# Moving the second-bank output evacuation from VectorE to ScalarE, with the semaphores and waits re-arranged around it

A Trainium2 kernel in raw Bass, reviewed for correctness before it was run.

## The reference

~~~python
import numpy as np
import jax
import jax.numpy as jnp
def _softmax(x, axis=-1):
    return jax.nn.softmax(x, axis=axis)
def _gelu(x):
    return jax.nn.gelu(x, approximate=True)
def _silu(x):
    return jax.nn.silu(x)
def _sigmoid(x):
    return jax.nn.sigmoid(x)
def _layernorm(x, axis=-1, eps=1e-05):
    m = jnp.mean(x, axis=axis, keepdims=True)
    v = jnp.var(x, axis=axis, keepdims=True)
    return (x - m) / jnp.sqrt(v + eps)
def _scatter_add(tgt, idx, src, axis=0):
    return tgt.at[idx].add(src)
def _segment_sum(src, seg, n):
    return jax.ops.segment_sum(src, seg, n)
kernel_name = 'mk_cond_resid_d2_seqx_r4_1a746b'
def setup_inputs(seed: int=0):
    np.random.seed(seed)
    _w = jnp.asarray
    def _rec_inputs():
        import jax
        import jax.numpy as jnp
        _rk = jax.random.key(seed)
        x = -7.109e-05 + 0.9999 * jax.random.normal(jax.random.fold_in(_rk, 1), (32, 64, 512), jnp.float32)
        _lenS = 64 - jax.random.randint(jax.random.fold_in(_rk, 7), (32,), 0, max(1, 64 // 4) + 1, jnp.int32)
        _lenS2 = 64 - jax.random.randint(jax.random.fold_in(_rk, 8), (32,), 0, max(1, 64 // 4) + 1, jnp.int32)
        itok_B_1_198 = jax.random.randint(jax.random.fold_in(_rk, 11), (32,), 1, 199, jnp.int32)
        itok_B_0_6 = jax.random.randint(jax.random.fold_in(_rk, 12), (32,), 0, 7, jnp.int32)
        return (x, itok_B_1_198, itok_B_0_6)
    x, itok_B_1_198, itok_B_0_6 = _rec_inputs()
    def _L0_cond_setup():
        import jax, jax.numpy as jnp
        import numpy as np
        B, C, T = (128, 64, 512)
        S, D = (200, 64)
        key = jax.random.key(seed)
        k1, k2, k3 = jax.random.split(key, 3)
        x = jax.random.normal(k1, (B, C, T), dtype=jnp.float32)
        conditions = jax.random.randint(k2, (B,), 0, S, dtype=jnp.int64)
        weights = jax.random.normal(k3, (S, C, D), dtype=jnp.float32) / jnp.sqrt(jnp.float32(C))
        return {'x': x, 'conditions': conditions, 'weights': weights}
    _L0_cond_all = _L0_cond_setup()
    _L0_cond_in = {k: v for k, v in _L0_cond_all.items() if k in ('weights',)}
    del _L0_cond_all
    def _L1_cond_setup():
        import jax, jax.numpy as jnp
        import numpy as np
        B, T, D_IN, D_OUT = (16, 512, 512, 512)
        N_ADAPTERS, RANK = (8, 16)
        key = jax.random.key(seed)
        k_x, k_w, k_a, k_b, k_s, k_idx = jax.random.split(key, 6)
        x = jax.random.normal(k_x, (B, T, D_IN), dtype=jnp.float32)
        W = jax.random.normal(k_w, (D_OUT, D_IN), dtype=jnp.float32) * (1.0 / np.sqrt(D_IN))
        A = jax.random.normal(k_a, (N_ADAPTERS, RANK, D_IN), dtype=jnp.float32) * 0.02
        Bm = jax.random.normal(k_b, (N_ADAPTERS, D_OUT, RANK), dtype=jnp.float32) * 0.02
        scalings = jnp.ones((N_ADAPTERS,), dtype=jnp.float32)
        adapter_idx = jax.random.randint(k_idx, (B,), 0, N_ADAPTERS, dtype=jnp.int32)
        return {'x': x, 'W': W, 'A': A, 'Bm': Bm, 'scalings': scalings, 'adapter_idx': adapter_idx}
    _L1_cond_all = _L1_cond_setup()
    _L1_cond_in = {k: v for k, v in _L1_cond_all.items() if k in ('W', 'A', 'Bm', 'scalings')}
    del _L1_cond_all
    return {'x': x, 'itok_B_1_198': itok_B_1_198, 'itok_B_0_6': itok_B_0_6, 'L0_cond_weights': _L0_cond_in['weights'], 'L1_cond_W': _L1_cond_in['W'], 'L1_cond_A': _L1_cond_in['A'], 'L1_cond_Bm': _L1_cond_in['Bm'], 'L1_cond_scalings': _L1_cond_in['scalings']}
def reference(x, itok_B_1_198, itok_B_0_6, L0_cond_weights, L1_cond_W, L1_cond_A, L1_cond_Bm, L1_cond_scalings):
    import jax
    import jax.numpy as jnp
    def _L0_cond_ref(x, conditions, weights):
        import jax, jax.numpy as jnp
        import numpy as np
        B, C, T = (128, 64, 512)
        S, D = (200, 64)
        w = weights[conditions]
        return jnp.einsum('bct,bcd->bdt', x, w)
    def _L1_cond_ref(x, W, A, Bm, scalings, adapter_idx):
        import jax, jax.numpy as jnp
        import numpy as np
        B, T, D_IN, D_OUT = (16, 512, 512, 512)
        N_ADAPTERS, RANK = (8, 16)
        H = jnp.einsum('btd,od->bto', x, W)
        A_b = A[adapter_idx]
        B_b = Bm[adapter_idx]
        s_b = scalings[adapter_idx]
        xa = jnp.einsum('btd,brd->btr', x, A_b)
        delta = jnp.einsum('btr,bor->bto', xa, B_b)
        delta = jax.lax.stop_gradient(delta * s_b[:, None, None])
        return H + delta
    x = x + _L0_cond_ref(x, itok_B_1_198, L0_cond_weights)
    x = x + _L1_cond_ref(x, L1_cond_W, L1_cond_A, L1_cond_Bm, L1_cond_scalings, itok_B_0_6)
    return x
_drawn_inputs = setup_inputs
def setup_inputs(seed=0):
    import zlib
    import numpy as np
    out = dict(_drawn_inputs(seed))
    spreads = {'L1_cond_scalings': (1.0, 0.2)}
    factors = {}
    for name, (base, spread) in spreads.items():
        noise = np.random.default_rng([zlib.crc32(name.encode()), seed]).standard_normal(out[name].shape)
        drawn = base * np.exp(spread * noise) if base else spread * noise
        out[name] = jnp.asarray(drawn.astype(out[name].dtype))
    for name, factor in factors.items():
        out[name] = (out[name] * factor).astype(out[name].dtype)
    return out
~~~

## The kernel before

This version passed the check below.

~~~python
from contextlib import ExitStack
import concourse.bass as bass
from concourse import mybir
def adapted_residual_kernel(nc, x, indices, w0, w_t, a_t, b_t, scalings, b_parts, out):
    fp32 = mybir.dt.float32
    fp32r = mybir.dt.float32r
    int32 = mybir.dt.int32
    ALU = mybir.AluOpType
    ACT = mybir.ActivationFunctionType
    ds = bass.ds
    SAMPLES, C, T = x.shape
    P = 128
    PER = P // C
    TILES = SAMPLES // PER
    PAIRS = TILES // 2
    K = T // P
    ADAPTERS, RANK, OUT = b_t.shape
    AC = PER * RANK
    ROW = AC + OUT + AC
    HALF = (OUT + AC) // 2
    BLOCK = 32
    GROUPS = 4
    BANK = 512
    TURN = 6
    WARM_UP = 18
    FIRST = (AC, 0)
    OUT0 = (HALF, HALF - AC)
    SKIP0 = (0, AC)
    LOW_RANK_AT = ((1, HALF - AC), (0, 0))
    ctx = ExitStack()
    with ctx:
        def sb(name, shape, dt):
            return ctx.enter_context(nc.sbuf_tensor(name, shape, dt))
        def ps(name, shape):
            return ctx.enter_context(nc.psum_tensor(name, shape, fp32))
        def sem(name):
            return ctx.enter_context(nc.semaphore(name))
        index_sb = sb("index_sb", [1, 2, SAMPLES], int32)
        x_sb = sb("x_sb", [P, 2, T], fp32)
        w0_sb = sb("w0_sb", [P, 2, P], fp32)
        ident = sb("ident", [P, P], fp32)
        w_raw = sb("w_raw", [P, K, OUT], fp32)
        moving = sb("moving", [P, 2, K, ROW], fp32r)
        a_raw = sb("a_raw", [P, ADAPTERS, K * RANK], fp32)
        a_table = sb("a_table", [P, ADAPTERS, 2, K * RANK], fp32r)
        b_first = sb("b_first", [P, 2, OUT], fp32)
        b_first_high = sb("b_first_high", [P, 2, OUT], fp32r)
        scales = sb("scales", [P, ADAPTERS], fp32)
        scale_first = sb("scale_first", [P, 2], fp32)
        scale_low = sb("scale_low", [P, 2], fp32)
        scale_sb = sb("scale_sb", [P, 1], fp32)
        b_raw = sb("b_raw", [P, OUT], fp32)
        b_split = sb("b_split", [P, 2, OUT], fp32r)
        b_table = sb("b_table", [C, ADAPTERS, OUT], fp32)
        b_stack = sb("b_stack", [P, 2, OUT], fp32r)
        y_high = sb("y_high", [P, 2, K * P], fp32r)
        y_low = sb("y_low", [P, 2, K * P], fp32r)
        warm = sb("warm", [1, 2], fp32)
        low_rows = sb("low_rows", [P, 1], fp32)
        odd_rows = sb("odd_rows", [P, 1], fp32)
        low_rank = sb("low_rank", [P, P], fp32)
        low_rank_high = sb("low_rank_high", [P, P], fp32r)
        low_rank_t = sb("low_rank_t", [P, 2, P], fp32r)
        out_sb = sb("out_sb", [P, TILES, OUT], fp32)
        y_ps = [ps(f"y_ps{i}", [P, K * P]) for i in range(2)]
        acc_ps = [[ps(f"acc_ps{i}_{j}", [P, BANK]) for j in range(2)] for i in range(2)]
        start_ps = ps("start_ps", [P, K // 2 * P])
        index_loaded = sem("index_loaded")
        first_x_loaded = sem("first_x_loaded")
        tile_loaded = [sem("even_tile_loaded"), sem("odd_tile_loaded")]
        w_loaded = [sem(f"w_loaded{j}") for j in range(2)]
        a_loaded = sem("a_loaded")
        b_loaded = sem("b_loaded")
        w0_cleared = sem("w0_cleared")
        ident_step = sem("ident_step")
        ident_ready = sem("ident_ready")
        warm_ready = sem("warm_ready")
        turned_cleared = sem("turned_cleared")
        odd_rows_ready = sem("odd_rows_ready")
        turned = sem("turned")
        w_diag = sem("w_diag")
        w_high_ready = sem("w_high_ready")
        w_low_ready = sem("w_low_ready")
        a_high_ready = sem("a_high_ready")
        a_ready = sem("a_ready")
        b_high_ready = sem("b_high_ready")
        b_low_ready = sem("b_low_ready")
        b_part_stored = [sem("b_high_stored"), sem("b_low_stored")]
        b_table_loaded = sem("b_table_loaded")
        scales_loaded = sem("scales_loaded")
        b_first_loaded = [sem("b_first_loaded0"), sem("b_first_loaded1")]
        low_rows_ready = sem("low_rows_ready")
        scale_first_ready = sem("scale_first_ready")
        b_first_high_ready = sem("b_first_high_ready")
        w0_ready = sem("w0_ready")
        a_cols_ready = sem("a_cols_ready")
        b_stack_ready = sem("b_stack_ready")
        last_bank0_done = sem("last_bank0_done")
        y_done = sem("y_done")
        y_half_done = sem("y_half_done")
        y_high_ready = sem("y_high_ready")
        y_half_high_ready = sem("y_half_high_ready")
        y_half_low_ready = sem("y_half_low_ready")
        y_low_ready = sem("y_low_ready")
        main_done = sem("main_done")
        low_rank_done = sem("low_rank_done")
        split_high = sem("split_high")
        low_rank_ready = sem("low_rank_ready")
        acc_done = sem("acc_done")
        out0_ready = sem("out0_ready")
        out1_ready = sem("out1_ready")
        stored = sem("stored")
        LOADED = 16 * (1 + PER)
        block = ctx.enter_context(nc.Block())
        def read_indices(eng, kind, t, count, tiles=1):
            _, values = nc.values_load_multi_w_load_instructions(
                index_sb[0:1, kind, ds(PER * t, PER * tiles)], engines=(eng.engine,), min_val=0, max_val=count - 1)
            return values
        def load_x(eng, t, odd):
            eng.dma_start(x_sb[:, odd, :], x[ds(PER * t, PER), :, :].rearrange("s c l -> (s c) l"),
                          ).then_inc(tile_loaded[odd], 16)
        @block.sync
        def _(sync):
            sync.dma_start(index_sb[:], indices.rearrange("(a i) n -> a i n", a=1)).then_inc(index_loaded, 16)
            def w0_of(t, tiles=1):
                return read_indices(sync, 0, t, w0.shape[0], tiles)
            def load_w0(which, odd):
                for s in range(PER):
                    sync.dma_start(w0_sb[s * C:(s + 1) * C, odd, s * C:(s + 1) * C],
                                   w0[ds(which[s], 1), :, :].rearrange("a c d -> (a c) d"),
                                   ).then_inc(tile_loaded[odd], 16)
            sync.wait_ge(index_loaded, 16)
            sync.wait_ge(w0_cleared, 1)
            load_w0(w0_of(0), 0)
            sync.dma_start(x_sb[:, 0, :], x[0:PER].rearrange("s c l -> (s c) l")).then_inc(first_x_loaded, 16)
            load_w0(w0_of(1), 1)
            sync.dma_start(b_raw[:], b_t.rearrange("a r n -> (a r) n")).then_inc(b_loaded, 16)
            which = w0_of(2)
            sync.wait_ge(y_done, 1)
            load_x(sync, 2, 0)
            load_w0(which, 0)
            which = w0_of(3)
            sync.wait_ge(y_done, 2)
            load_x(sync, 3, 1)
            load_w0(which, 1)
            def load_table(part):
                sync.wait_ge(b_part_stored[part], 16)
                for g in (2 * part, 2 * part + 1):
                    sync.dma_start(b_table[g * RANK:(g + 1) * RANK, :, :], b_parts[part].rearrange("a r n -> r a n"),
                                   ).then_inc(b_table_loaded, 16)
            load_table(0)
            sync.wait_ge(y_done, 3)
            load_x(sync, 4, 0)
            which = w0_of(4)
            load_table(1)
            load_w0(which, 0)
            sync.wait_ge(y_done, 4)
            load_x(sync, 5, 1)
            load_w0(w0_of(5), 1)
            with sync.Fori(3, PAIRS) as n:
                for odd in range(2):
                    sync.wait_ge(y_done, 2 * n + odd - 1)
                    load_x(sync, 2 * n + odd, odd)
                    load_w0(w0_of(2 * n + odd), odd)
            last, odd = TILES - 1, 1
            sync.wait_ge(out1_ready, TILES)
            sync.dma_start(out[PER * last:, :, OUT0[odd]:].rearrange("s c l -> (s c) l"),
                           out_sb[:, last, OUT0[odd]:]).then_inc(stored, 16)
        @block.gpsimd
        def _(pool):
            nc.gpsimd.memset(ident[:], 0.0).then_inc(ident_step, 1)
            nc.gpsimd.memset(w0_sb[:], 0.0).then_inc(w0_cleared, 1)
            pool.wait_ge(ident_step, 1)
            nc.gpsimd.affine_select(out=ident[:], in_=ident[:], compare_op=ALU.not_equal, fill=1.0,
                                    base=0, pattern=[[-1, P]], channel_multiplier=1).then_inc(ident_ready, 1)
            pool.wait_ge(ident_ready, 1)
            def add_identity(turn, odd):
                pool.wait_ge(tile_loaded[odd], LOADED * (turn + 1) - (0 if odd else 16))
                nc.gpsimd.tensor_tensor(out=w0_sb[:, odd, :], in0=w0_sb[:, odd, :], in1=ident[:],
                                        op=ALU.add).then_inc(w0_ready, 1)
            def adapters_of(t):
                return read_indices(pool, 1, t, ADAPTERS)
            def take_a(which, t, odd, first=False):
                at = 0 if odd else AC + OUT
                if not first:
                    pool.wait_ge(main_done, t - 1)
                for s in range(PER):
                    dst = moving[:, :, :, at + s * RANK:at + (s + 1) * RANK].rearrange("p h k r -> p (h k) r")
                    src = a_table[:, ds(which[s], 1), :, :].rearrange("p a h (k r) -> p (a h k) r", k=K)
                    nc.gpsimd.tensor_copy(dst, src.bitcast(fp32)).then_inc(a_cols_ready, 1)
            def first_scales():
                pool.wait_ge(scales_loaded, 16)
                pool.wait_ge(a_cols_ready, 2)
                for t in range(2):
                    for s in range(PER):
                        nc.gpsimd.tensor_copy(scale_first[s * C:(s + 1) * C, t:t + 1],
                                              scales[s * C:(s + 1) * C, ds(first[t][s], 1)],
                                              ).then_inc(scale_first_ready, 1)
                pool.wait_ge(scale_first_ready, 2 * PER)
                pool.wait_ge(low_rows_ready, 1 + PER)
                nc.gpsimd.tensor_tensor(out=scale_low[:], in0=scale_first[:], in1=low_rows[:].to_broadcast([P, 2]),
                                        op=ALU.mult).then_inc(scale_first_ready, 1)
            pool.wait_ge(index_loaded, 16)
            first = read_indices(pool, 1, 0, ADAPTERS, 2)
            first = [first[0:PER], first[PER:]]
            def load_first_b(t, s):
                pool.dma_start(b_first[s * C:(s + 1) * C, t, :],
                               b_t[ds(first[t][s], 1), :, :].to_broadcast([GROUPS, RANK, OUT]),
                               ).then_inc(b_first_loaded[t], 16)
            pool.wait_ge(w_loaded[0], 16)
            load_first_b(0, 0)
            load_first_b(0, 1)
            add_identity(0, 0)
            pool.wait_ge(a_ready, 1)
            take_a(first[0], 0, 0, first=True)
            load_first_b(1, 0)
            first_scales()
            add_identity(0, 1)
            load_first_b(1, 1)
            take_a(first[1], 1, 1, first=True)
            with pool.Fori(1, PAIRS) as n:
                add_identity(n, 0)
                take_a(adapters_of(2 * n), 2 * n, 0)
                add_identity(n, 1)
                take_a(adapters_of(2 * n + 1), 2 * n + 1, 1)
        @block.scalar
        def _(act):
            def load_w(j):
                act.dma_start(w_raw[:, 2 * j:2 * j + 2, :],
                              w_t[2 * j * P:2 * (j + 1) * P, :].rearrange("(k p) n -> p k n", p=P),
                              ).then_inc(w_loaded[j], 16)
            load_w(0)
            act.dma_start(a_raw[:], a_t).then_inc(a_loaded, 16)
            load_w(1)
            act.wait_ge(warm_ready, 1)
            nc.scalar.activation(warm[0:1, 1:2], warm[0:1, 0:1], ACT.Copy)
            def high_of_y(t, odd):
                act.wait_ge(y_done, t + 1)
                nc.scalar.activation(y_high[:, odd, :], y_ps[odd][:], ACT.Copy).then_inc(y_high_ready, 1)
            def copy_bank0(t, odd):
                act.wait_ge(acc_done, t + 1)
                nc.scalar.activation(
                    out_sb[:, ds(t, 1), 0:OUT0[odd]].rearrange("p a n -> p (a n)"),
                    acc_ps[odd][0][:, SKIP0[odd]:SKIP0[odd] + OUT0[odd]], ACT.Copy).then_inc(out0_ready, 1)
            def store(t):
                act.wait_ge(out1_ready, t + 1)
                act.wait_ge(out0_ready, t + 1)
                act.dma_start(out[ds(PER * t, PER), :, :].rearrange("(a s) c l -> (s c) a l", a=1),
                              out_sb[:, ds(t, 1), :]).then_inc(stored, 16)
            for k in range(K):
                act.wait_ge(w_diag, k + 1)
                nc.scalar.activation(moving[:, 0, k, AC:AC + OUT], w_raw[:, k, :], ACT.Copy).then_inc(w_high_ready, 1)
                if k == 1:
                    load_x(act, 1, 1)
                    act.dma_start(scales[:], scalings.rearrange("(a n) -> a n", a=1).to_broadcast([P, ADAPTERS]),
                                  ).then_inc(scales_loaded, 16)
                    act.dma_start(scale_sb[:], scalings.rearrange("(a n) -> a n", n=1).to_broadcast([ADAPTERS, RANK]),
                                  ).then_inc(b_loaded, 16)
            act.wait_ge(y_half_done, 1)
            nc.scalar.activation(y_high[:, 0, 0:K // 2 * P], start_ps[:],
                                 ACT.Copy).then_inc(y_half_high_ready, 1)
            act.wait_ge(y_done, 1)
            nc.scalar.activation(y_high[:, 0, K // 2 * P:], y_ps[0][:, K // 2 * P:],
                                 ACT.Copy).then_inc(y_high_ready, 1)
            def high_of_b(t):
                act.wait_ge(b_first_loaded[t], 16 * PER)
                nc.scalar.activation(b_first_high[:, t, :], b_first[:, t, :], ACT.Copy,
                                     scale=scale_low[:, t:t + 1]).then_inc(b_first_high_ready, 1)
            def store_b(part):
                act.dma_start(b_parts[part].rearrange("a r n -> (a r) n"),
                              b_split[:, part, :].bitcast(fp32)).then_inc(b_part_stored[part], 16)
            act.wait_ge(scale_first_ready, 2 * PER + 1)
            high_of_b(0)
            act.wait_ge(b_loaded, 16 * 2)
            nc.scalar.activation(b_split[:, 0, :], b_raw[:], ACT.Copy, scale=scale_sb[:, 0:1]).then_inc(b_high_ready, 1)
            act.wait_ge(b_high_ready, 1)
            store_b(0)
            high_of_y(1, 1)
            act.wait_ge(b_low_ready, 1)
            store_b(1)
            high_of_b(1)
            high_of_y(2, 0)
            copy_bank0(0, 0)
            high_of_y(3, 1)
            copy_bank0(1, 1)
            with act.Fori(1, PAIRS - 1) as n:
                high_of_y(2 * n + 2, 0)
                store(2 * n - 2)
                copy_bank0(2 * n, 0)
                high_of_y(2 * n + 3, 1)
                store(2 * n - 1)
                copy_bank0(2 * n + 1, 1)
            store(TILES - 4)
            store(TILES - 3)
            copy_bank0(TILES - 2, 0)
            store(TILES - 2)
            last, odd = TILES - 1, 1
            act.wait_ge(last_bank0_done, 1)
            nc.scalar.activation(out_sb[:, last, 0:OUT0[odd]],
                                 acc_ps[odd][0][:, SKIP0[odd]:SKIP0[odd] + OUT0[odd]],
                                 ACT.Copy).then_inc(out0_ready, 1)
            act.wait_ge(out0_ready, TILES)
            act.dma_start(out[PER * last:, :, 0:OUT0[odd]].rearrange("s c l -> (s c) l"),
                          out_sb[:, last, 0:OUT0[odd]]).then_inc(stored, 16)
            act.wait_ge(stored, 16 * (TILES + 1))
        @block.vector
        def _(dve):
            nc.vector.memset(warm[:], 0.0).then_inc(warm_ready, 1)
            nc.vector.memset(low_rank[:], 0.0).then_inc(turned_cleared, 1)
            nc.vector.memset(low_rows[:], 0.0).then_inc(low_rows_ready, 1)
            dve.wait_ge(low_rows_ready, 1)
            for s in range(PER):
                nc.vector.memset(low_rows[s * C + C // 2:(s + 1) * C, :], 1.0).then_inc(low_rows_ready, 1)
            def low_of_y(t, odd):
                dve.wait_ge(y_high_ready, t + 1)
                nc.vector.tensor_tensor(out=y_low[:, odd, :], in0=y_ps[odd][:],
                                        in1=y_high[:, odd, :].bitcast(fp32),
                                        op=ALU.subtract).then_inc(y_low_ready, 1)
            def low_rank_part(t, odd, meanwhile=None):
                bank, at = LOW_RANK_AT[odd]
                dve.wait_ge(low_rank_done, t + 1)
                for rows in range(P // BLOCK):
                    s = rows * BLOCK // C
                    own = acc_ps[odd][bank][rows * BLOCK:(rows + 1) * BLOCK, at + s * RANK:at + (s + 1) * RANK]
                    twice = own.rearrange("p (h r) -> p h r", h=1).to_broadcast([BLOCK, 2, RANK])
                    for pair in range(2):
                        to = s * C + pair * BLOCK
                        block = low_rank[to:to + BLOCK, rows * BLOCK:(rows + 1) * BLOCK]
                        nc.vector.transpose(block.rearrange("p (h r) -> p h r", h=2), twice).then_inc(turned, 1)
                which = meanwhile and meanwhile()
                dve.wait_ge(turned, 2 * (P // BLOCK) * (t + 1))
                nc.vector.tensor_scalar(low_rank_high[:], low_rank[:], odd_rows[:, 0:1], None,
                                        ALU.mult).then_inc(split_high, 1)
                dve.wait_ge(split_high, t + 1)
                nc.vector.tensor_tensor(out=low_rank_t[:, odd, :], in0=low_rank[:], in1=low_rank_high[:].bitcast(fp32),
                                        op=ALU.subtract).then_inc(low_rank_ready, 1)
                return which
            def copy_bank1(t, odd):
                dve.wait_ge(acc_done, t + 1)
                nc.vector.tensor_copy(out_sb[:, ds(t, 1), OUT0[odd]:OUT].rearrange("p a n -> p (a n)"),
                                      acc_ps[odd][1][:, 0:OUT - OUT0[odd]]).then_inc(out1_ready, 1)
            def adapters_of(t):
                return read_indices(dve, 1, t, ADAPTERS)
            def take_b(which, odd):
                for s in range(PER):
                    nc.vector.tensor_copy(b_stack[s * C:(s + 1) * C, odd, :],
                                          b_table[:, ds(which[s], 1), :].rearrange("p a n -> p (a n)"),
                                          ).then_inc(b_stack_ready, 1)
            def make_b(t):
                dve.wait_ge(scale_first_ready, 2 * PER)
                dve.wait_ge(b_first_high_ready, t + 1)
                nc.vector.scalar_tensor_tensor(out=b_stack[:, t, :], in0=b_first[:, t, :],
                                               scalar=scale_first[:, t:t + 1],
                                               in1=b_first_high[:, t, :].bitcast(fp32),
                                               op0=ALU.mult, op1=ALU.subtract).then_inc(b_stack_ready, PER)
            def low_of_w(k):
                dve.wait_ge(w_high_ready, k + 1)
                nc.vector.tensor_tensor(out=moving[:, 1, k, AC:AC + OUT], in0=w_raw[:, k, :],
                                        in1=moving[:, 0, k, AC:AC + OUT].bitcast(fp32),
                                        op=ALU.subtract).then_inc(w_low_ready, 1)
            def add_diagonal(k):
                dve.wait_ge(w_loaded[k // 2], 16)
                diag = w_raw[:, k, k * P:(k + 1) * P]
                nc.vector.tensor_tensor(out=diag, in0=diag, in1=ident[:], op=ALU.add).then_inc(w_diag, 1)
            dve.wait_ge(ident_ready, 1)
            dve.wait_ge(index_loaded, 16)
            first = [adapters_of(0), adapters_of(1)]
            nc.vector.tensor_reduce(odd_rows[:], ident[:].rearrange("p (q h r) -> p h q r", h=2, r=RANK)[:, 1],
                                    mybir.AxisListType.XY, ALU.add).then_inc(odd_rows_ready, 1)
            add_diagonal(0)
            add_diagonal(1)
            dve.wait_ge(a_loaded, 16)
            nc.vector.tensor_copy(a_table[:, :, 0, :], a_raw[:]).then_inc(a_high_ready, 1)
            dve.wait_ge(a_high_ready, 1)
            nc.vector.tensor_tensor(out=a_table[:, :, 1, :], in0=a_raw[:],
                                    in1=a_table[:, :, 0, :].bitcast(fp32),
                                    op=ALU.subtract).then_inc(a_ready, 1)
            low_of_w(0)
            add_diagonal(2)
            add_diagonal(3)
            low_of_w(1)
            low_of_w(2)
            low_of_w(3)
            dve.wait_ge(y_half_high_ready, 1)
            nc.vector.tensor_tensor(out=y_low[:, 0, 0:K // 2 * P], in0=start_ps[:],
                                    in1=y_high[:, 0, 0:K // 2 * P].bitcast(fp32),
                                    op=ALU.subtract).then_inc(y_half_low_ready, 1)
            dve.wait_ge(y_high_ready, 1)
            nc.vector.tensor_tensor(out=y_low[:, 0, K // 2 * P:], in0=y_ps[0][:, K // 2 * P:],
                                    in1=y_high[:, 0, K // 2 * P:].bitcast(fp32),
                                    op=ALU.subtract).then_inc(y_low_ready, 1)
            dve.wait_ge(turned_cleared, 1)
            dve.wait_ge(odd_rows_ready, 1)
            make_b(0)
            low_rank_part(0, 0)
            dve.wait_ge(b_high_ready, 1)
            nc.vector.scalar_tensor_tensor(out=b_split[:, 1, :], in0=b_raw[:], scalar=scale_sb[:, 0:1],
                                           in1=b_split[:, 0, :].bitcast(fp32),
                                           op0=ALU.mult, op1=ALU.subtract).then_inc(b_low_ready, 1)
            low_of_y(1, 1)
            first.append(adapters_of(2))
            copy_bank1(0, 0)
            low_of_y(2, 0)
            low_rank_part(1, 1)
            make_b(1)
            first.append(adapters_of(3))
            copy_bank1(1, 1)
            low_of_y(3, 1)
            low_rank_part(2, 0)
            dve.wait_ge(b_table_loaded, 16 * GROUPS)
            take_b(first[2], 0)
            which = adapters_of(4)
            copy_bank1(2, 0)
            low_of_y(4, 0)
            take_b(first[3], 1)
            low_rank_part(3, 1)
            take_b(which, 0)
            which = adapters_of(5)
            copy_bank1(3, 1)
            low_of_y(5, 1)
            take_b(which, 1)
            def tile(t, odd):
                which = low_rank_part(t, odd, lambda: adapters_of(t + 2))
                copy_bank1(t, odd)
                low_of_y(t + 2, odd)
                take_b(which, odd)
            with dve.Fori(2, PAIRS - 1) as n:
                tile(2 * n, 0)
                tile(2 * n + 1, 1)
            low_rank_part(TILES - 2, 0)
            dve.wait_ge(low_rank_ready, TILES - 1)
            low_rank_part(TILES - 1, 1)
            copy_bank1(TILES - 2, 0)
            copy_bank1(TILES - 1, 1)
        @block.tensor
        def _(pe):
            def layer0(t, odd, halves=False):
                pe.wait_ge(w0_ready, t + 1)
                for k in range(K):
                    y_bank = start_ps if halves and k < K // 2 else y_ps[odd]
                    last = nc.tensor.matmul(y_bank[:, k * P:(k + 1) * P],
                                            x_sb[:, odd, k * P:(k + 1) * P], w0_sb[:, odd, :],
                                            start=True, stop=True)
                    if halves and k == K // 2 - 1:
                        last.then_inc(y_half_done, 1)
                last.then_inc(y_done, 1)
            def main_bank(t, odd, bank, started, between={}):
                at = FIRST[odd] + bank * HALF
                for n, (y, part) in enumerate(((y_high, 0), (y_high, 1), (y_low, 0))):
                    if n == 2:
                        if not started and t == 0:
                            pe.wait_ge(y_half_low_ready, 1)
                        pe.wait_ge(y_low_ready, t + 1)
                    for k in range(K):
                        if not started and t == 0 and n == 0 and k == K // 2:
                            pe.wait_ge(y_high_ready, 1)
                        if not started and t == 0 and n < 2:
                            pe.wait_ge((w_high_ready, w_low_ready)[n], k + 1)
                        if (n, k) in between:
                            between[n, k]()
                        ins = nc.tensor.matmul(acc_ps[odd][bank][:, 0:HALF], y[:, odd, k * P:(k + 1) * P],
                                               moving[:, part, k, at:at + HALF],
                                               start=(n == 0 and k == 0), stop=(n == 2 and k == K - 1))
                return ins
            def delta_bank0(t, odd):
                pe.wait_ge(low_rank_ready, t + 1)
                pe.wait_ge(b_stack_ready, PER * (t + 1))
                return nc.tensor.matmul(acc_ps[odd][0][:, SKIP0[odd]:SKIP0[odd] + OUT0[odd]],
                                        low_rank_t[:, odd, :], b_stack[:, odd, 0:OUT0[odd]],
                                        start=False, stop=True, skip_group_check=True)
            def delta_bank1(t, odd):
                nc.tensor.matmul(acc_ps[odd][1][:, 0:OUT - OUT0[odd]], low_rank_t[:, odd, :],
                                 b_stack[:, odd, OUT0[odd]:OUT], start=False, stop=True,
                                 skip_group_check=True).then_inc(acc_done, 1)
            def delta(t, odd):
                delta_bank0(t, odd)
                delta_bank1(t, odd)
            def layer1(t, odd, started=True, between={}):
                if not started and t == 0:
                    pe.wait_ge(y_half_high_ready, 1)
                else:
                    pe.wait_ge(y_high_ready, t + 1)
                pe.wait_ge(a_cols_ready, PER * (t + 1))
                if started:
                    pe.wait_ge(out0_ready, t - 1)
                    pe.wait_ge(out1_ready, t - 1)
                with_a = LOW_RANK_AT[odd][0]
                main_bank(t, odd, with_a, started).then_inc(low_rank_done, 1)
                main_bank(t, odd, 1 - with_a, True, between).then_inc(main_done, 1)
            def tile(t, odd):
                layer1(t, odd)
                layer0(t + 2, odd)
                delta(t, odd)
            pe.wait_ge(ident_ready, 1)
            for _ in range(WARM_UP):
                nc.tensor.matmul(start_ps[:, 0:P], ident[:], ident[:], start=True, stop=True)
            pe.wait_ge(first_x_loaded, 16)
            layer0(0, 0, halves=True)
            layer1(0, 0, started=False, between={(0, 0): lambda: layer0(1, 1)})
            layer0(2, 0)
            delta(0, 0)
            layer1(1, 1, started=False)
            layer0(3, 1)
            delta(1, 1)
            with pe.Fori(2, TILES - 2, TURN) as first:
                for j in range(TURN):
                    tile(first + j, j % 2)
            last = TILES - 1
            layer1(last - 1, 0)
            layer1(last, 1, between={
                (1, 0): lambda: delta(last - 1, 0)})
            delta_bank0(last, 1).then_inc(last_bank0_done, 1)
            delta_bank1(last, 1)
def kernel(x, itok_B_1_198, itok_B_0_6, L0_cond_weights, L1_cond_W, L1_cond_A, L1_cond_Bm, L1_cond_scalings):
    import numpy as np
    import concourse.bacc as bacc
    from concourse import mybir as mb
    from concourse.bass_utils import run_bass_kernel_spmd
    n_adapters, rank, d_in = L1_cond_A.shape
    P = 128
    K = d_in // P
    arrays = {
        "x": np.asarray(x),
        "indices": np.stack([np.asarray(itok_B_1_198), np.asarray(itok_B_0_6)]),
        "w0": np.asarray(L0_cond_weights),
        "w_t": np.asarray(L1_cond_W).T,
        "a_t": np.asarray(L1_cond_A).reshape(n_adapters, rank, K, P).transpose(3, 0, 2, 1).reshape(P, n_adapters, K * rank),
        "b_t": np.asarray(L1_cond_Bm).transpose(0, 2, 1),
        "scalings": np.asarray(L1_cond_scalings),
    }
    arrays = {name: np.ascontiguousarray(a) for name, a in arrays.items()}
    nc = bacc.Bacc("TRN2", target_bir_lowering=False, num_devices=1)
    args = [nc.dram_tensor(name, a.shape, mb.dt.from_np(a.dtype), kind="ExternalInput").ap()
            for name, a in arrays.items()]
    args.append(nc.dram_tensor("b_parts", (2,) + arrays["b_t"].shape, mb.dt.float32, kind="Internal").ap())
    args.append(nc.dram_tensor("out", arrays["x"].shape, mb.dt.float32, kind="ExternalOutput").ap())
    adapted_residual_kernel(nc, *args)
    result = run_bass_kernel_spmd(nc, [arrays], core_ids=[0])
    return result.results[0]["out"]
~~~

## The change

Each tile's result sits in two PSUM banks; ScalarE copied bank 0 and VectorE copied bank 1. VectorE carries the residual split, the low-rank transposes and the adapter-matrix copies, so this version gives both bank copies to ScalarE for every tile but the last. `take_b` gets its own wait on `acc_done`, to protect `b_stack` now that VectorE no longer waits there for a copy. The last tile's bank 1 stays on VectorE under a new semaphore, `last_out1_ready`, so the final two copies and stores run side by side.

~~~diff
--- before.py
+++ after.py
@@ -95,8 +95,9 @@
         w0_ready = sem("w0_ready")
         a_cols_ready = sem("a_cols_ready")
         b_stack_ready = sem("b_stack_ready")
         last_bank0_done = sem("last_bank0_done")
+        last_out1_ready = sem("last_out1_ready")
         y_done = sem("y_done")
         y_half_done = sem("y_half_done")
         y_high_ready = sem("y_high_ready")
         y_half_high_ready = sem("y_half_high_ready")
@@ -162,9 +163,9 @@
                     sync.wait_ge(y_done, 2 * n + odd - 1)
                     load_x(sync, 2 * n + odd, odd)
                     load_w0(w0_of(2 * n + odd), odd)
             last, odd = TILES - 1, 1
-            sync.wait_ge(out1_ready, TILES)
+            sync.wait_ge(last_out1_ready, 1)
             sync.dma_start(out[PER * last:, :, OUT0[odd]:].rearrange("s c l -> (s c) l"),
                            out_sb[:, last, OUT0[odd]:]).then_inc(stored, 16)
         @block.gpsimd
         def _(pool):
@@ -241,11 +242,15 @@
                 act.wait_ge(acc_done, t + 1)
                 nc.scalar.activation(
                     out_sb[:, ds(t, 1), 0:OUT0[odd]].rearrange("p a n -> p (a n)"),
                     acc_ps[odd][0][:, SKIP0[odd]:SKIP0[odd] + OUT0[odd]], ACT.Copy).then_inc(out0_ready, 1)
+            def copy_bank1(t, odd):
+                nc.scalar.activation(
+                    out_sb[:, ds(t, 1), OUT0[odd]:OUT].rearrange("p a n -> p (a n)"),
+                    acc_ps[odd][1][:, 0:OUT - OUT0[odd]], ACT.Copy).then_inc(out1_ready, 1)
             def store(t):
+                act.wait_ge(out0_ready, t + 1)
                 act.wait_ge(out1_ready, t + 1)
-                act.wait_ge(out0_ready, t + 1)
                 act.dma_start(out[ds(PER * t, PER), :, :].rearrange("(a s) c l -> (s c) a l", a=1),
                               out_sb[:, ds(t, 1), :]).then_inc(stored, 16)
             for k in range(K):
                 act.wait_ge(w_diag, k + 1)
@@ -280,20 +285,25 @@
             store_b(1)
             high_of_b(1)
             high_of_y(2, 0)
             copy_bank0(0, 0)
+            copy_bank1(0, 0)
             high_of_y(3, 1)
             copy_bank0(1, 1)
+            copy_bank1(1, 1)
             with act.Fori(1, PAIRS - 1) as n:
                 high_of_y(2 * n + 2, 0)
                 store(2 * n - 2)
                 copy_bank0(2 * n, 0)
+                copy_bank1(2 * n, 0)
                 high_of_y(2 * n + 3, 1)
                 store(2 * n - 1)
                 copy_bank0(2 * n + 1, 1)
+                copy_bank1(2 * n + 1, 1)
             store(TILES - 4)
             store(TILES - 3)
             copy_bank0(TILES - 2, 0)
+            copy_bank1(TILES - 2, 0)
             store(TILES - 2)
             last, odd = TILES - 1, 1
             act.wait_ge(last_bank0_done, 1)
             nc.scalar.activation(out_sb[:, last, 0:OUT0[odd]],
@@ -334,15 +344,12 @@
                 dve.wait_ge(split_high, t + 1)
                 nc.vector.tensor_tensor(out=low_rank_t[:, odd, :], in0=low_rank[:], in1=low_rank_high[:].bitcast(fp32),
                                         op=ALU.subtract).then_inc(low_rank_ready, 1)
                 return which
-            def copy_bank1(t, odd):
-                dve.wait_ge(acc_done, t + 1)
-                nc.vector.tensor_copy(out_sb[:, ds(t, 1), OUT0[odd]:OUT].rearrange("p a n -> p (a n)"),
-                                      acc_ps[odd][1][:, 0:OUT - OUT0[odd]]).then_inc(out1_ready, 1)
             def adapters_of(t):
                 return read_indices(dve, 1, t, ADAPTERS)
-            def take_b(which, odd):
+            def take_b(which, t, odd):
+                dve.wait_ge(acc_done, t - 1)
                 for s in range(PER):
                     nc.vector.tensor_copy(b_stack[s * C:(s + 1) * C, odd, :],
                                           b_table[:, ds(which[s], 1), :].rearrange("p a n -> p (a n)"),
                                           ).then_inc(b_stack_ready, 1)
@@ -398,41 +405,38 @@
                                            in1=b_split[:, 0, :].bitcast(fp32),
                                            op0=ALU.mult, op1=ALU.subtract).then_inc(b_low_ready, 1)
             low_of_y(1, 1)
             first.append(adapters_of(2))
-            copy_bank1(0, 0)
             low_of_y(2, 0)
             low_rank_part(1, 1)
             make_b(1)
             first.append(adapters_of(3))
-            copy_bank1(1, 1)
             low_of_y(3, 1)
             low_rank_part(2, 0)
             dve.wait_ge(b_table_loaded, 16 * GROUPS)
-            take_b(first[2], 0)
+            take_b(first[2], 2, 0)
             which = adapters_of(4)
-            copy_bank1(2, 0)
             low_of_y(4, 0)
-            take_b(first[3], 1)
+            take_b(first[3], 3, 1)
             low_rank_part(3, 1)
-            take_b(which, 0)
+            take_b(which, 4, 0)
             which = adapters_of(5)
-            copy_bank1(3, 1)
             low_of_y(5, 1)
-            take_b(which, 1)
+            take_b(which, 5, 1)
             def tile(t, odd):
                 which = low_rank_part(t, odd, lambda: adapters_of(t + 2))
-                copy_bank1(t, odd)
                 low_of_y(t + 2, odd)
-                take_b(which, odd)
+                take_b(which, t + 2, odd)
             with dve.Fori(2, PAIRS - 1) as n:
                 tile(2 * n, 0)
                 tile(2 * n + 1, 1)
             low_rank_part(TILES - 2, 0)
             dve.wait_ge(low_rank_ready, TILES - 1)
             low_rank_part(TILES - 1, 1)
-            copy_bank1(TILES - 2, 0)
-            copy_bank1(TILES - 1, 1)
+            last, odd = TILES - 1, 1
+            dve.wait_ge(acc_done, TILES)
+            nc.vector.tensor_copy(out_sb[:, last, OUT0[odd]:OUT],
+                                  acc_ps[odd][1][:, 0:OUT - OUT0[odd]]).then_inc(last_out1_ready, 1)
         @block.tensor
         def _(pe):
             def layer0(t, odd, halves=False):
                 pe.wait_ge(w0_ready, t + 1)
~~~

## The check

The check is the build for the chip, then a run in the instruction-level simulator with its race detector on. The run must end, and the outputs must be finite and agree with the reference within bounds. The ways it can end:

A. it passes
B. a data race: two accesses to the same memory (SBUF, PSUM or DRAM) that nothing orders, a PSUM bank conflict among them
C. a semaphore race: a wait that different increments can meet, or an increment or clear that is not ordered with a wait and can change what the wait sees
D. deadlock or hang: instructions wait on each other for ever, whether the build finds the cycle, the simulator stops, or the run times out
E. NaN or inf turns up in an output or on the way
F. wrong values: finite, but they differ from the reference by more than the check allows
G. a read of memory that was never written or still holds another tile's data, or an access out of bounds
H. the build refuses the kernel: no space, an operand or instruction that the hardware rules do not allow, or a check of the builder such as low-precision accumulation
I. the chip stops the program with an error

## The review, before the run

Sizes: TILES = 16, PER = 2, PAIRS = 8, HALF = 272, OUT0 = (272, 240). The removed VectorE `copy_bank1(t)` did more than copy. Its `acc_done` wait could also have ordered later VectorE writes, so each of those is checked.

**`b_stack` reuse (highest risk).** `delta(t-2)` on TensorE reads `b_stack[:, odd]`, and `take_b(..., t, odd)` overwrites it. The new `dve.wait_ge(acc_done, t - 1)` is right, because `delta(t-2)` makes the (t-1)th increment. The straight-line calls wait for 1, 2, 3 and 4 for tiles 2 to 5; the loop passes `t + 2`, giving 5 to 14. Every caller has the new argument.

**`low_rank` and `low_rank_high` scratch.** These are single buffers. `low_rank_part(t+1)` overwrites what the closing subtract of `low_rank_part(t)` reads. Some pairs, such as tiles 0/1 and 1/2, no longer have an `acc_done` wait of their own between them.
- The chain survives. The subtract increments `low_rank_ready`, and `delta_bank0(t)` waits for t+1. `layer1(t+1)` follows on TensorE and raises `low_rank_done` to t+2, which the next `low_rank_part` awaits.
- The exception is tile 15, whose first bank precedes `delta(14)`. The retained `dve.wait_ge(low_rank_ready, TILES - 1)` covers it.

**`y_low` reuse.** `low_of_y(t+2)` can now run before `delta(t)`. It waits on `y_high_ready`, which follows `y_done` t+3. That comes from `layer0(t+2)`, issued after all of `layer1(t)`, the last reader. The Trainium skill's "TensorE: Matmul & The Clock Gate" says matmuls complete in program order.

**PSUM banks.**
- The Trainium skill's "PSUM — Partial Sum Buffer" makes even two engines' reads of one bank and quadrant a collision.
- ScalarE's `copy_bank1(t)` has no wait of its own, but `copy_bank0(t)` directly before it on the same queue waits `acc_done` t+1. That implies the transposes of tile t have ended.
- TensorE rewrites the pair only after `out0_ready` and `out1_ready` reach t-1 in `layer1`. VectorE's next transposes follow that write.
- While VectorE transposes tile t, ScalarE may copy tile t-1, which is in the other `acc_ps` pair.
- The `y_ps` accesses keep their TensorE, ScalarE, VectorE order.

**Transposes against bank reuse.** TensorE used to learn that tile t-2's transposes were over partly through VectorE's `out1_ready`. It still learns it from `low_rank_ready` in `delta(t-2)`.

**Counts.**
- `out1_ready`: ScalarE copies tiles 0 and 1, then 2 to 13 in six trips, then 14, making 15. The largest wait is 15, in `store(14)`; TensorE needs at most 14.
- `out0_ready` still reaches 16, and so does `acc_done`: 2 + 12 + 2.
- `last_out1_ready`: one increment and one wait.
- `stored`: 15 full stores plus two halves gives 17 × 16, matching `16 * (TILES + 1)`.

**Deadlock.** ScalarE runs `high_of_y(t+2)`, `store(t-2)`, then both copies of t. TensorE runs `layer1(t)`, `layer0(t+2)`, `delta(t)`. `layer1(t)` needs copies only from t-2, and `high_of_y(t+2)` needs only `layer0(t+2)`. VectorE's `take_b(t+2)` waits for `delta(t)`, whose inputs VectorE produced earlier. The preamble steps through: `low_of_y(4)` needs `layer0(4)`, before `delta(2)`; `low_rank_part(3)` needs `delta(2)`, whose `take_b` is earlier.

**Last tile.** VectorE waits `acc_done` 16 and copies 272 columns to `out_sb[:, 15, 240:512]`. ScalarE writes 0:240 from the other bank. SyncE stores only after `last_out1_ready`.

**Shapes, numerics and build.** Slices match the old ones: 240 columns even, 272 odd. Both paths are fp32 copies. The ScalarE form already exists in `copy_bank0`, and one more semaphore takes the kernel to about 50. `out_sb` has a slot per tile, so stores in flight are never overwritten.

Least trust: the implicit ordering of the `low_rank` scratch between tiles, now through TensorE in the preamble. It closes.

A 93%, B 3%, C 1%, D 1%, E 0.3%, F 0.7%, G 0.3%, H 0.5%, I 0.2%

Forecast: A.

## The result

The version passed the check.

## An earlier try

An earlier version of this change failed with a semaphore race:

~~~text
SemaphoreRace: DVE (I-1171) increments semaphore 147:out1_ready from 15 to 16 and is not ordered after Activation (I-720)'s wait for it >= 15, which can be met by Activation (I-717) (incremented it to 15) and also by this update: on hardware the wait may pass after either.
~~~

From that version to this one:

~~~diff
--- before.py
+++ after.py
@@ -96,6 +96,7 @@
         a_cols_ready = sem("a_cols_ready")
         b_stack_ready = sem("b_stack_ready")
         last_bank0_done = sem("last_bank0_done")
+        last_out1_ready = sem("last_out1_ready")
         y_done = sem("y_done")
         y_half_done = sem("y_half_done")
         y_high_ready = sem("y_high_ready")
@@ -163,7 +164,7 @@
                     load_x(sync, 2 * n + odd, odd)
                     load_w0(w0_of(2 * n + odd), odd)
             last, odd = TILES - 1, 1
-            sync.wait_ge(out1_ready, TILES)
+            sync.wait_ge(last_out1_ready, 1)
             sync.dma_start(out[PER * last:, :, OUT0[odd]:].rearrange("s c l -> (s c) l"),
                            out_sb[:, last, OUT0[odd]:]).then_inc(stored, 16)
         @block.gpsimd
@@ -434,7 +435,7 @@
             last, odd = TILES - 1, 1
             dve.wait_ge(acc_done, TILES)
             nc.vector.tensor_copy(out_sb[:, last, OUT0[odd]:OUT],
-                                  acc_ps[odd][1][:, 0:OUT - OUT0[odd]]).then_inc(out1_ready, 1)
+                                  acc_ps[odd][1][:, 0:OUT - OUT0[odd]]).then_inc(last_out1_ready, 1)
         @block.tensor
         def _(pe):
             def layer0(t, odd, halves=False):
~~~

## Why

The earlier try shows one place where this change raced, which is who increments `out1_ready`. Its only differences from the passing version are the `last_out1_ready` declaration, SyncE's wait and the increment on VectorE's final copy.

**Two incrementers on one counter.** In that try ScalarE made 15 increments: tiles 0 and 1, tiles 2 to 13 in six trips of two, then tile 14. VectorE made the sixteenth. `store(TILES - 2)` on ScalarE waits for `out1_ready` at 15.

The wait placed before VectorE's copy is `dve.wait_ge(acc_done, TILES)`, which TensorE satisfies in `delta_bank1(last, 1)`. TensorE's last `out1_ready` wait is for 14, so nothing on that path waits for ScalarE's copy of tile 14. Fourteen ScalarE increments plus VectorE's one also make 15. The store could then read `out_sb` columns 272:512 of tile 14, an even tile, too early. The tool said that the wait "can be met by Activation (I-717) (incremented it to 15) and also by this update".

Now ScalarE alone increments `out1_ready`, up to 15. `last_out1_ready` has one increment and one wait, `sync.wait_ge(last_out1_ready, 1)`. The base version had a single incrementer too, VectorE.

**`b_stack`.** The removed VectorE copy carried an `acc_done` wait that also protected `b_stack`. `dve.wait_ge(acc_done, t - 1)` replaces it, since `delta(t-2)` makes increment t-1. For tiles 2, 3 and 4 the preceding `low_rank_part` already implies that delta, through TensorE's order. For tile 5 and every loop call it does not, so the line is needed there.

- Without the wait, `take_b` could overwrite the operand that `delta(t-2)` reads (not run).
- With `t` in place of `t - 1`, the straight-line `take_b(which, 5, 1)` would wait for `delta(4)`. That call stands before the VectorE loop, and `low_rank_part(4)` stands inside it. `delta(4)` on TensorE waits for `low_rank_part(4)`, so the two would wait for ever (not run).

**`low_rank` scratch.** Between tiles 0/1, 1/2 and 2/3 no VectorE wait now covers the previous tile's subtract directly. The order runs through TensorE: `delta_bank0(t)` waits `pe.wait_ge(low_rank_ready, t + 1)`, `layer1(t+1)` comes later on that queue, and `low_rank_part(t+1)` waits for its `low_rank_done`. Tile 15 breaks the pattern because its first bank precedes `delta(last - 1, 0)`. The kept `dve.wait_ge(low_rank_ready, TILES - 1)` covers it; dropping it would leave that reuse to queue order alone (not run). The two `low_rank_t` halves are safe because `layer1(t)` follows `delta(t-2)`.

**PSUM banks.** ScalarE's `copy_bank1` has no wait, but each call directly follows `copy_bank0` of the same tile, with `act.wait_ge(acc_done, t + 1)`. Called on its own or first, it could read the bank during matmuls or transposes (not run). TensorE refills a pair only after both ready counters reach t-1. In the last tile ScalarE reads bank 0 and VectorE bank 1.

The runs do not show that each kept or added wait is necessary, since the shared counter is the only fault that was run. Nor do they show whether the move saves time.

## On a chip

No run on a chip is shown. By the code every shared PSUM bank is ordered by semaphores, but the Trainium skill's "PSUM — Partial Sum Buffer" says hardware neither arbitrates nor stalls on a collision, so the chip relies on those waits and on each engine's queue order. The speed of two ScalarE copies per tile is also open.

## The review in hindsight

The forecast was right. The deciding work was looking for what the removed copy's `acc_done` wait had ordered: the review matched `dve.wait_ge(acc_done, t - 1)` to `delta(t-2)`, followed the `low_rank` scratch through TensorE, and found the last tile's exception with its kept wait.

There is one real gap. The `out1_ready` line names ScalarE for the 15 copies, but it argues from totals: "making 15. The largest wait is 15, in `store(14)`". The earlier try balances by the same arithmetic, with 15 increments from ScalarE, one from VectorE, and waits of 15 and 16. Totals alone would therefore have passed the version that raced. What separates the two is who increments the counter and whether the increments are ordered with each wait, and the review did not say that a single incrementer is what the wait for 15 depends on, though the earlier try's fix was to add `last_out1_ready` for exactly that.

Two smaller points: the scratch pairs were given by example, "such as tiles 0/1 and 1/2", without naming 2/3, whose `acc_done` waits are for earlier tiles, and the reuse of the `low_rank_t` halves was not mentioned. Neither changes the result.

## What to carry to other kernels

When work moves to another engine but one exception stays behind, list which engine makes each increment of every counter involved. Matching totals are not enough: for a wait below the final count, check whether any unordered increment, from another engine or a DMA, can stand in for the one it needs. When an instruction with a wait is removed, find everything later on that queue that relied on the wait, and give each a wait of its own or a chain through another engine.
